# A change to a kernel

A Trainium2 kernel in Tile for eight cores. Each change is traced through the code before it is run; then its result is given, and at the end why.

## The inputs

From the reference program:

~~~python
kernel_name = 'mk_adaln_d1_jaxref_r8_25ebad'
~~~

The reference program's inputs, by name, type and shape, before any split over the cores:

~~~text
L0_attn_hidden_states: bfloat16 [8, 256, 256]
L0_attn_Wq: bfloat16 [256, 256]
L0_attn_Wk: bfloat16 [64, 256]
L0_attn_Wv: bfloat16 [64, 256]
L0_attn_Wo: bfloat16 [256, 256]
L0_ffn_gate_w: bfloat16 [16, 256]
L0_ffn_expert_bias: bfloat16 [16]
L0_ffn_w1: bfloat16 [16, 256, 176]
L0_ffn_w2: bfloat16 [16, 176, 256]
L0_ffn_w3: bfloat16 [16, 256, 176]
L0_ffn_sw1: bfloat16 [256, 352]
L0_ffn_sw2: bfloat16 [352, 256]
L0_ffn_sw3: bfloat16 [256, 352]
L0_c: bfloat16 [8, 256]
L0_wmod: bfloat16 [256, 1536]
~~~

## The kernel

This version passes the check below.

~~~python
import numpy as np
import ml_dtypes
import concourse.bass as bass
from concourse import mybir
from concourse.libnrt import PhysicalAddress, get_dma_mask_from_physical, logical_to_physical_core_id
BF = mybir.dt.bfloat16
F32 = mybir.dt.float32
AF = mybir.ActivationFunctionType
OP = mybir.AluOpType
AX = mybir.AxisListType
EIGHT = ("core_a", "core_b", "hbm")
def input_shard_spec():
    return {
        "L0_attn_hidden_states": (EIGHT, None, None),
        "L0_c": (EIGHT, None),
    }
def _rope_tables():
    inv = (1.0 / np.float32(1000000.0) ** (np.arange(0, 32, 2, dtype=np.float32) / np.float32(32))).astype(np.float32)
    fr = np.arange(256, dtype=np.float32)[:, None] * inv[None, :]
    cos = np.concatenate([np.cos(fr), np.cos(fr)], 1)
    sin = np.concatenate([-np.sin(fr), np.sin(fr)], 1)
    t = np.stack([cos, sin], 1).astype(np.float32)
    return np.ascontiguousarray(t.reshape(2, 128, 2, 32).transpose(1, 0, 2, 3).reshape(128, 128)).astype(ml_dtypes.bfloat16)
NEG = -30000.0
C_ID, C_MA, C_MB, C_B20, C_B21, C_L, C_F = range(7)
def _consts():
    c = np.zeros((128, 7, 128), np.float32)
    c[:, C_ID] = np.eye(128)
    r = np.arange(128) % 64
    w = np.arange(128)
    c[:, C_MA] = np.where(w[None] <= r[:, None], 0.0, NEG)
    c[:, C_MB] = np.where((w[None] >= r[:, None] + 1) & (w[None] <= r[:, None] + 64), 0.0, NEG)
    t = np.arange(128)
    b20 = np.zeros((128, 128))
    b20[t[64:], t[64:] - 64] = 1
    b20[:64, 0] = 1
    b21 = np.zeros((128, 128))
    b21[t[:64], t[:64] + 64] = 1
    b21[64:, 0] = 1
    c[:, C_B20] = b20
    c[:, C_B21] = b21
    c[:, C_L, 127] = 1
    c[:, C_F, 0] = 1
    return c.reshape(128, 7 * 128).astype(ml_dtypes.bfloat16)
def kernel(tc, ins, outs):
    nc = tc.nc
    out = outs[0]
    x_d = ins["L0_attn_hidden_states"]
    c_d = ins["L0_c"]
    V, S, G, T, SP = nc.vector, nc.scalar, nc.gpsimd, nc.tensor, nc.sync
    const_d = nc.inline_tensor(_consts(), name="k_consts")
    rope_d = nc.inline_tensor(_rope_tables(), name="k_rope")
    with tc.sbuf_pool(name="sb", bufs=1) as sb, tc.psum_pool(name="ps", bufs=1) as pp:
        def bank(n, shape, dt=F32, name="bank"):
            return pp.tile(shape, dt, tag=f"b{n}", name=name)
        def t(shape, dt, name):
            return sb.tile(shape, dt, name=name, tag=name)
        with tc.manual_schedule(engines={ET.PE, ET.Activation, ET.DVE, ET.Pool, ET.SP}):
            _body(tc, nc, ins, out, t, bank, sb, const_d, rope_d)
ET = mybir.EngineType
def _body(tc, nc, ins, out, t, bank, sb, const_d, rope_d):
    x_d = ins["L0_attn_hidden_states"]
    c_d = ins["L0_c"]
    V, S, G, T, SP = nc.vector, nc.scalar, nc.gpsimd, nc.tensor, nc.sync
    S.preload_act_table_set("exp_and_others")
    cT = t([128, 2], BF, "cT")
    G.dma_start(out=cT[:], in_=c_d[0].rearrange("(p j) -> p j", p=128))
    wz = t([128, 512], BF, "wz")
    V.memset(wz[:], 0.0)
    x = t([128, 2, 256], BF, "x")
    SP.dma_start(out=x[:], in_=x_d[0].rearrange("(t p) f -> p t f", p=128))
    wq = t([128, 2, 256], BF, "wq")
    S.dma_start(out=wq[:], in_=ins["L0_attn_Wq"][:, :].rearrange("(t p) f -> p t f", p=128))
    wmod = t([128, 2, 1536], BF, "wmod")
    wmod_v = ins["L0_wmod"][:, :].rearrange("(p j) f -> p j f", p=128)
    SP.dma_start(out=wmod[:, :, 0:512], in_=wmod_v[:, :, 0:512])
    wkv = t([128, 256], BF, "wkv")
    S.dma_start(out=wkv[0:64, :], in_=ins["L0_attn_Wk"][:, :])
    SP.dma_start(out=wkv[64:128, :], in_=ins["L0_attn_Wv"][:, :])
    rope = t([128, 2, 2, 32], BF, "rope")
    SP.dma_start(out=rope[:], in_=rope_d[:, :].rearrange("p (a b c) -> p a b c", a=2, b=2))
    idt = t([128, 128], BF, "idt")
    idn = idt[:]
    G.memset(idn, 0.0)
    G.affine_select(out=idn, in_=idn, compare_op=OP.not_equal, fill=1.0, base=0, pattern=[[-1, 128]], channel_multiplier=1)
    cen = t([128, 128], BF, "cen")
    G.tensor_copy(cen[:], idn)
    for p0 in (64, 96):
        G.tensor_scalar(cen[p0:p0 + 32, p0:p0 + 32], idt[p0:p0 + 32, p0:p0 + 32], -1.0 / 32, None, OP.add)
    con = t([128, 7, 128], BF, "con")
    SP.dma_start(out=con[:], in_=const_d[:, :].rearrange("p (a b) -> p a b", a=7))
    SP.dma_start(out=wmod[:, :, 512:1536], in_=wmod_v[:, :, 512:1536])
    wo = t([128, 2, 256], BF, "wo")
    SP.dma_start(out=wo[:], in_=ins["L0_attn_Wo"][:, :].rearrange("(t p) f -> p t f", p=128))
    gw = t([16, 256], BF, "gw")
    SP.dma_start(out=gw[:], in_=ins["L0_ffn_gate_w"][:, :])
    eb = t([128, 16], BF, "eb")
    SP.dma_start(out=eb[:], in_=ins["L0_ffn_expert_bias"][:].unsqueeze(0).to_broadcast([128, 16]))
    sw13 = t([128, 2, 2, 384], BF, "sw13")
    G.memset(sw13[:, :, :, 352:384], 0.0)
    SP.dma_start(out=sw13[:, 0, :, 0:352], in_=ins["L0_ffn_sw1"][:, :].rearrange("(j p) f -> p j f", p=128))
    SP.dma_start(out=sw13[:, 1, :, 0:352], in_=ins["L0_ffn_sw3"][:, :].rearrange("(j p) f -> p j f", p=128))
    w13 = t([128, 2, 2, 16, 176], BF, "w13")
    for m, nm_ in ((0, "L0_ffn_w1"), (1, "L0_ffn_w3")):
        v = ins[nm_][:, :, :].rearrange("e (j p) i -> j p e i", p=128)
        for j in range(2):
            SP.dma_start(out=w13[:, m, j], in_=v[j])
    sw2 = t([128, 3, 256], BF, "sw2")
    SP.dma_start(out=sw2[:, 0:2], in_=ins["L0_ffn_sw2"][0:256, :].rearrange("(t p) d -> p t d", p=128))
    SP.dma_start(out=sw2[0:96, 2], in_=ins["L0_ffn_sw2"][256:352, :])
    w2 = t([128, 22, 256], BF, "w2")
    w2v = ins["L0_ffn_w2"][:, :, :].rearrange("e i d -> (e i) d").rearrange("(p t) d -> p t d", p=128)
    SP.dma_start(out=w2[:], in_=w2v)
    vn = t([128, 2, 2, 33], BF, "vn")
    g3 = t([128, 25, 256], BF, "g3")
    cmp = t([128, 2, 4, 4], F32, "cmp")
    mhalf = t([128, 1], F32, "mhalf")
    G.memset(mhalf[:], -0.5)
    st = t([128, 2, 6], F32, "st")
    mv = t([128, 2, 2], F32, "mv")
    ve = t([128, 2], F32, "ve")
    rs = t([128, 2], F32, "rs")
    std = t([128, 2], BF, "std")
    xc = t([128, 2, 256], BF, "xc")
    th = t([128, 2], F32, "th")
    S.activation(th[:], cT[:], AF.Tanh, scale=0.5)
    ch = t([128, 2], F32, "ch")
    scf = t([128, 2], F32, "scf")
    sc = t([128, 3, 2], BF, "sc")
    res = t([128, 2, 2], F32, "res")
    for tt in range(2):
        V.bn_stats(st[:, tt], x[:, tt])
    V.tensor_scalar(ch[:], cT[:], 0.5, None, OP.mult)
    V.scalar_tensor_tensor(scf[:], th[:], 1.0, ch[:], OP.add, OP.mult)
    for tt in range(2):
        V.bn_aggr(mv[:, tt], st[:, tt])
    V.tensor_copy(sc[:, 0], scf[:])
    for tt in range(2):
        V.tensor_scalar(xc[:, tt], x[:, tt], mv[:, tt, 0:1], None, OP.subtract)
    G.tensor_scalar(ve[:], mv[:, :, 1], 1e-5, None, OP.add)
    G.tensor_tensor(rs[:], ve[:], mhalf[:, 0:1].to_broadcast([128, 2]), OP.pow)
    G.tensor_tensor(std[:], ve[:], rs[:], OP.mult)
    G.tensor_tensor(res[:, 0], scf[:], sc[:, 0], OP.subtract)
    G.tensor_copy(sc[:, 1], res[:, 0])
    G.tensor_tensor(res[:, 1], res[:, 0], sc[:, 1], OP.subtract)
    G.tensor_copy(sc[:, 2], res[:, 1])
    rsq = t([128, 2], F32, "rsq")
    G.tensor_tensor(rsq[:], rs[:], rs[:], OP.mult)
    G.memset(vn[:, :, :, 32:33], 1.0)
    ind = t([128, 4], BF, "ind")
    G.memset(ind[:], 0.0)
    for h in range(4):
        G.memset(ind[32 * h:32 * h + 32, h:h + 1], 1.0)
    wqkvT = t([128, 2, 384], BF, "wqkvT")
    warm_ps = bank(3, [128, 512], name="warm_ps")
    def warm0(n):
        for _ in range(n):
            T.matmul(warm_ps[:], wz[:, 0:128], wz[:], start=True, stop=True)
    warm0(5)
    wps = bank(1, [128, 2, 256], BF, name="wT_ps")
    wps2 = bank(6, [128, 2, 128], name="wT2_ps")
    for j in range(2):
        for ot in range(2):
            T.transpose(wps[:, j, ot * 128:(ot + 1) * 128], wq[:, ot, j * 128:(j + 1) * 128], idn)
    S.copy(wqkvT[:, :, 0:256], wps[:])
    S.preload_act_table_set("sqrt_and_others")
    warm0(1)
    hps = []
    def xtrans(tt):
        ps = [bank(n, [128, 128], BF, name="hT_ps") for n in ((2, 7), (3, 5))[tt]]
        hps.append(ps)
        for j in range(2):
            T.transpose(ps[j][:], xc[:, tt, j * 128:(j + 1) * 128], idn)
    mps = bank(0, [128, 512], name="mod_ps")
    for n in (2, 3, 0, 1):
        for k in range(2):
            T.matmul(mps[:, n:n + 1], wmod[:, k, n * 128:(n + 1) * 128], sc[:, 0, k:k + 1], start=(k == 0), stop=(k == 1))
    xtrans(0)
    for j in range(2):
        T.matmul(wps2[:, j], wkv[:, j * 128:(j + 1) * 128], cen[:], start=True, stop=True)
    xtrans(1)
    sab = t([128, 2], BF, "sab")
    ca1 = t([128, 2], F32, "ca1")
    V.tensor_scalar(ca1[:], mps[:, 2:4], 1.0, None, OP.add)
    V.tensor_copy(sab[:], mps[:, 0:2])
    hT = t([128, 2, 256], BF, "hT")
    for tt in range(2):
        for j in range(2):
            V.tensor_scalar(hT[:, j, tt * 128:(tt + 1) * 128], hps[tt][j][:], ca1[:, j:j + 1], None, OP.mult)
        if tt == 0:
            V.tensor_copy(wqkvT[:, :, 256:384], wps2[:])
    for z in range(2):
        T.matmul(mps[0:1, 128 + z * 128: 256 + z * 128], std[:, z:z + 1], idn, start=True, stop=True, skip_group_check=True)
    stdr = t([1, 256], BF, "stdr")
    S.copy(stdr[:], mps[0:1, 128:384])
    bps = [bank(1, [1, 256], name="bias_ps"), bank(6, [1, 128], name="bias2_ps")]
    biasr = t([1, 384], BF, "biasr")
    for z, (lo, hi) in enumerate(((0, 256), (256, 384))):
        for j in range(2):
            T.matmul(bps[z][:], sab[:, j:j + 1], wqkvT[:, j, lo:hi], start=(j == 0), stop=(j == 1))
    V.tensor_copy(biasr[:, 0:256], bps[0][:])
    S.copy(biasr[:, 256:384], bps[1][:])
    qps = []
    for tt in range(2):
        qps.append(bank(4 + tt, [128, 384], name="qkv_ps"))
    def qkv(tt, j):
        T.matmul(qps[tt][:], hT[:, j, tt * 128:(tt + 1) * 128], wqkvT[:, j], start=(j == 0), stop=False)
    def shift(tt):
        T.matmul(qps[tt][:], stdr[:, tt * 128:(tt + 1) * 128], biasr[:], start=False, stop=True)
    qkv(0, 0)
    qkv(0, 1)
    qkv(1, 0)
    shift(0)
    qkv(1, 1)
    shift(1)
    qcp = []
    def qkvc(tt, gs=(0, 1, 2)):
        if 0 in gs:
            qcp.append(bank(2 + tt, [128, 3, 128], name="qkvc_ps"))
        ps = qcp[tt]
        for g in gs:
            for j in range(2):
                T.matmul(ps[:, g], wqkvT[:, j, g * 128:(g + 1) * 128], hT[:, j, tt * 128:(tt + 1) * 128], start=(j == 0), stop=False)
            T.matmul(ps[:, g], biasr[:, g * 128:(g + 1) * 128], stdr[:, tt * 128:(tt + 1) * 128], start=False, stop=True)
    sqT = t([128, 2, 3, 128], BF, "sqT")
    s2p = [bank((7, 1)[tt], [128, 12], name="s2_ps") for tt in range(2)]
    def square(tt):
        S.activation(sqT[:, tt], qcp[tt][:], AF.Square)
    def s2mm(tt):
        for g in range(3):
            T.matmul(s2p[tt][:, 4 * g:4 * g + 4], sqT[:, tt, g], ind[:], start=True, stop=True)
    qf = t([128, 2, 12, 32], BF, "qf")
    for tt in range(2):
        S.activation(qf[:, tt].rearrange("p h d -> p (h d)"), qps[tt][:], AF.Identity, scale=rs[:, tt:tt + 1])
    qkvc(0)
    square(0)
    qkvc(1, (0, 1))
    s2mm(0)
    qkvc(1, (2,))
    m23 = bank(6, [128, 16], name="mod2_ps")
    m2 = m23[:, 0:12].rearrange("p (j n) -> p j n", j=4)
    m3 = m23[:, 12:16]
    for j in range(4):
        for k in range(2):
            base = (512, 640, 1280, 1408)[j]
            T.matmul(m2[:, j], wmod[:, k, base: base + 128], sc[:, :, k], start=(k == 0), stop=(k == 1))
    for n in range(4):
        for k in range(2):
            base = 768 + n * 128
            T.matmul(m3[:, n:n + 1], wmod[:, k, base: base + 128], sc[:, 0, k:k + 1], start=(k == 0), stop=(k == 1))
    gas = t([128, 4], F32, "gas")
    gaf = t([128, 6], F32, "gaf")
    gb = t([128, 2, 256], F32, "gb")
    def floor_mag(eng, dst, g, shape, name):
        ab = t(shape, F32, name + "_ab")
        sn = t(shape, F32, name + "_sn")
        eng.tensor_scalar(ab[:], g[:], 0.25, -0.25, OP.max, OP.add)
        eng.tensor_scalar(sn[:], g[:], -0.25, None, OP.min)
        eng.tensor_tensor(ab[:], ab[:], sn[:], OP.add)
        eng.tensor_scalar(sn[:], g[:], 0.0, 0.5, OP.is_ge, OP.mult)
        eng.tensor_tensor(dst, ab[:], sn[:], OP.add)
    sps = [None] * 4
    def masks(i):
        sp = sps[i] = bank(i, [128, 4, 128], name="s_ps")
        T.matmul(sp[:, 1:4], idn, con[:, C_MB].unsqueeze(1).to_broadcast([128, 3, 128]), start=True, stop=False, skip_group_check=True)
        T.matmul(sp[:, 0], idn, con[:, C_MA], start=False, stop=False, skip_group_check=True)
    masks(0)
    masks(2)
    ra = t([128, 2, 10, 32], BF, "ra")
    rb = t([128, 2, 10, 32], BF, "rb")
    rr = t([128, 2, 10, 32], BF, "rr")
    s1 = t([128, 2, 10], F32, "s1")
    mq = t([128, 2, 12], F32, "mq")
    G.memset(mq[:], 0.0)
    eps6 = t([128, 1], F32, "eps6")
    G.memset(eps6[:], 1e-6)
    sdq = t([128, 2, 12], F32, "sdq")
    var = t([128, 2, 12], F32, "var")
    rq = t([128, 2, 12], F32, "rq")
    nb = t([128, 2, 2], F32, "nb")
    qs = t([128, 2, 4, 128], BF, "qs")
    qkT = t([128, 4, 256], BF, "qkT")
    dga = t([128, 6, 128], BF, "dga")
    ones = t([128, 128], BF, "ones")
    G.memset(ones[:], 1.0)
    def rope_mul(eng, tt, a, e):
        n = e - a
        eng.tensor_tensor(ra[:, tt, a:e], qf[:, tt, a:e], rope[:, tt, 0].unsqueeze(1).to_broadcast([128, n, 32]), OP.mult)
        for z in range(2):
            eng.tensor_tensor(rb[:, tt, a:e, z * 16:(z + 1) * 16], qf[:, tt, a:e, (1 - z) * 16:(2 - z) * 16],
                              rope[:, tt, 1, z * 16:(z + 1) * 16].unsqueeze(1).to_broadcast([128, n, 16]), OP.mult)
    def rope_add(eng, tt, a, e):
        eng.tensor_tensor(rr[:, tt, a:e], ra[:, tt, a:e], rb[:, tt, a:e], OP.add)
    def stats(tt):
        V.tensor_reduce(s1[:, tt], rr[:, tt], AX.X, OP.add)
    def stats2(tt):
        V.scalar_tensor_tensor(mq[:, tt, 0:10], s1[:, tt], 1.0 / 32, s1[:, tt], OP.mult, OP.mult)
    def stats3(tt):
        V.scalar_tensor_tensor(var[:, tt], s2p[tt][:], rsq[:, tt:tt + 1], mq[:, tt], OP.mult, OP.subtract)
        S.activation(sdq[:, tt], var[:, tt], AF.Sqrt, bias=eps6[:], scale=1.0 / 32)
    def stats4(tt):
        V.reciprocal(rq[:, tt], sdq[:, tt])
    def qnorm(tt):
        V.tensor_tensor(qs[:, tt, 0:2].rearrange("p a (h d) -> p (a h) d", d=32), rr[:, tt, 0:8],
                        rq[:, tt, 0:8].unsqueeze(2).to_broadcast([128, 8, 32]), OP.mult)
    def knorm(tt, heads=(0, 1)):
        for a in heads:
            V.tensor_scalar(qs[:, tt, 2 + a].rearrange("p (r d) -> p r d", d=32), rr[:, tt, 8 + a].unsqueeze(1).to_broadcast([128, 4, 32]),
                            rq[:, tt, 8 + a:9 + a], nb[:, tt, a:a + 1], OP.mult, OP.add)
    qTp = {}
    def qktrans(tt):
        qTp[tt] = [bank(4 + tt, [128, 2, 128], BF, name="qkT_ps"), bank((7, 6)[tt], [128, 2, 128], BF, name="kT_ps")]
        for a in (0, 1, 3, 2):
            T.transpose(qTp[tt][a // 2][:, a % 2], qs[:, tt, a], idn)
    def qkcopy(tt):
        for lo, hi in ((0, 2), (2, 4)):
            (V.tensor_copy, S.copy)[tt](qkT[:, lo:hi, tt * 128:(tt + 1) * 128], qTp[tt][lo // 2][:])
    woT = [t([128, 256], BF, f"woT{j}") for j in range(2)]
    vw_ps = bank(7, [128, 4, 66], name="vw_ps")
    B = {(0, 0): C_ID, (0, 1): C_L, (1, 0): C_ID, (1, 1): C_F, (2, 0): C_B20, (2, 1): C_B21, (3, 0): C_F, (3, 1): C_ID}
    vw = t([128, 4, 66], BF, "vw")
    def emit_vw():
        for b in range(4):
            for tt in range(2):
                T.matmul(vw_ps[:, b], con[:, B[b, tt]], vn[:, tt].rearrange("p h d -> p (h d)"), start=(tt == 0), stop=(tt == 1))
        S.copy(vw[:], vw_ps[:])
    scl = 256.0 / (np.sqrt(32.0) * 30.0)
    x2 = t([128, 2, 256], F32, "x2")
    st2 = t([128, 2, 6], F32, "st2")
    mv2 = t([128, 2, 2], F32, "mv2")
    rs2 = t([128, 2], F32, "rs2")
    sd2 = t([128, 2], F32, "sd2")
    eps5 = t([128, 1], F32, "eps5")
    xh2 = t([128, 2, 2, 128], BF, "xh2")
    h2T = t([128, 2, 256], BF, "h2T")
    attT = t([128, 2, 256], BF, "attT")
    on = t([128, 4, 4, 32], BF, "on")
    ths, mxs, tms, prs, pTps, pTs, ops = ({} for _ in range(7))
    def scores(u):
        hf, i = divmod(u, 4)
        for b in (2 * hf, 2 * hf + 1):
            k0 = (0, 0, 64, 128)[b]
            for hh in range(2):
                T.matmul(sps[i][hh * 64:(hh + 1) * 64, b], qkT[32 * i:32 * i + 32, hh, 64 * b:64 * b + 64],
                         qkT[32 * i:32 * i + 32, 2 + hh, k0:k0 + 128], start=False, stop=True, skip_group_check=True,
                         tile_position=(32 * i, 64 * hh))
    def tanh(u):
        hf, i = divmod(u, 4)
        ths[u] = t([128, 2, 128], F32, f"th{u}")
        S.activation(ths[u][:], sps[i][:, 2 * hf:2 * hf + 2], AF.Tanh, scale=float(scl))
    def vmax(u):
        mxs[u] = t([128, 2], F32, f"mx{u}")
        V.tensor_reduce(mxs[u][:], ths[u][:], AX.X, OP.max)
    def vsub(u, eng=V):
        tms[u] = t([128, 2, 128], F32, f"tm{u}")
        eng.tensor_tensor(tms[u][:], ths[u][:], mxs[u][:].unsqueeze(2).to_broadcast([128, 2, 128]), OP.subtract)
    def exp(u):
        prs[u] = t([128, 2, 128], BF, f"pr{u}")
        S.activation(prs[u][:], tms[u][:], AF.Exp, scale=30.0)
    def ptrans(u):
        pTps[u] = bank(4 + u % 2, [128, 2, 128], BF, name="pT_ps")
        for b in range(2):
            T.transpose(pTps[u][:, b], prs[u][:, b], idn)
    def pcopy(u):
        pTs[u] = t([128, 2, 128], BF, f"pT{u}")
        if u in (3,):
            S.copy(pTs[u][:], pTps[u][:])
        else:
            V.tensor_copy(pTs[u][:], pTps[u][:])
    def pv(u):
        hf, i = divmod(u, 4)
        if u % 2 == 0:
            opp[u // 2] = bank(6 + u // 2 % 2, [128, 2, 2, 33], name="o_ps")
        ops[u] = opp[u // 2][:, u % 2]
        for b in range(2):
            for hh in range(2):
                T.matmul(ops[u][hh * 64:(hh + 1) * 64, b], pTs[u][:, b, hh * 64:(hh + 1) * 64], vw[:, 2 * hf + b, 33 * hh:33 * hh + 33],
                         start=True, stop=True, tile_position=(0, 64 * hh))
    rcs, opp = {}, {}
    def orecip(v):
        rcs[v] = t([128, 2, 2], F32, f"rc{v}")
        V.reciprocal(rcs[v][:], opp[v][:, :, :, 32])
    def omul(v):
        hf, i = divmod(2 * v, 4)
        V.tensor_tensor(on[:, 2 * hf:2 * hf + 2, i:i + 2].rearrange("p b i d -> p i b d"), opp[v][:, :, :, 0:32],
                        rcs[v][:].unsqueeze(3).to_broadcast([128, 2, 2, 32]), OP.mult)
    def post1a(tt):
        otp = bank((3, 1)[tt], [128, 2, 128], BF, name="oT_ps")
        for b in range(2):
            T.transpose(otp[:, b], on[:, 2 * tt + b].rearrange("p i d -> p (i d)"), idn)
        return otp
    def post1b(tt, otp):
        V.tensor_copy(attT[:, :, tt * 128:(tt + 1) * 128].rearrange("p h (b r) -> p b h r", b=2), otp[:].rearrange("p b (h r) -> p b h r", h=2))
    xps = []
    for tt in range(2):
        xps.append(None)
    def post2a(tt):
        xps[tt] = bank(2 + tt, [128, 256], name="wo_ps")
        T.matmul(xps[tt][:], idn, x[:, tt], start=True, stop=False)
    def post2(tt):
        for j in range(2):
            T.matmul(xps[tt][:], attT[:, j, tt * 128:(tt + 1) * 128], woT[j][:], start=False, stop=(j == 1))
    def bn2(tt):
        V.bn_stats(st2[:, tt], xps[tt][:])
        V.bn_aggr(mv2[:, tt], st2[:, tt])
    def warm(n, w=512, b=4):
        ps = bank(b, [128, 512], name="warm_ps")
        for w in (n if isinstance(n, tuple) else (w,) * n):
            T.matmul(ps[:, 0:w], wz[:, 0:128], wz[:, 0:w], start=True, stop=True)
    def rb_half(tt, z):
        V.tensor_tensor(rb[:, tt, 0:8, z * 16:(z + 1) * 16], qf[:, tt, 0:8, (1 - z) * 16:(2 - z) * 16],
                        rope[:, tt, 1, z * 16:(z + 1) * 16].unsqueeze(1).to_broadcast([128, 8, 16]), OP.mult)
    sb_ = t([128, 2], F32, "sb_")
    cb1 = t([128, 2], F32, "cb1")
    rope_mul(V, 0, 0, 8)
    rope_mul(G, 0, 8, 10)
    rope_add(V, 0, 0, 8)
    rope_add(G, 0, 8, 10)
    V.tensor_tensor(ra[:, 1, 0:8], qf[:, 1, 0:8], rope[:, 1, 0].unsqueeze(1).to_broadcast([128, 8, 32]), OP.mult)
    rope_mul(G, 1, 8, 10)
    rope_add(G, 1, 8, 10)
    rb_half(1, 0)
    rb_half(1, 1)
    stats(0)
    rope_add(V, 1, 0, 8)
    stats2(0)
    stats3(0)
    square(1)
    s2mm(1)
    masks(3)
    masks(1)
    stats(1)
    V.tensor_reduce(gas[:], m2, AX.X, OP.add)
    stats4(0)
    stats2(1)
    V.scalar_tensor_tensor(nb[:, 0], s1[:, 0, 8:10], -1.0 / 32, rq[:, 0, 8:10], OP.mult, OP.mult)
    S.activation(qs[:, 0, 3].rearrange("p (r d) -> p r d", d=32), rr[:, 0, 9].unsqueeze(1).to_broadcast([128, 4, 32]), AF.Identity,
                 bias=nb[:, 0, 1:2], scale=rq[:, 0, 9:10])
    stats3(1)
    S.preload_act_table_set("exp_and_others")
    qnorm(0)
    knorm(0, (0,))
    qktrans(0)
    stats4(1)
    V.scalar_tensor_tensor(nb[:, 1], s1[:, 1, 8:10], -1.0 / 32, rq[:, 1, 8:10], OP.mult, OP.mult)
    floor_mag(G, gaf[:, 0:4], gas, [128, 4], "ga")
    for tt in range(2):
        G.tensor_tensor(vn[:, tt, :, 0:32], qf[:, tt, 10:12], rq[:, tt, 10:12].unsqueeze(2).to_broadcast([128, 2, 32]), OP.mult)
        G.tensor_scalar(dga[:, tt], idn, gaf[:, tt:tt + 1], None, OP.mult)
    qkcopy(0)
    V.tensor_copy(sb_[:], m3[:, 0:2])
    V.tensor_scalar(cb1[:], m3[:, 2:4], 1.0, None, OP.add)
    gbb = t([128, 2], BF, "gbb")
    G.tensor_copy(gbb[:], gaf[:, 2:4])
    def dgates(lo, hi):
        for hb in range(lo, hi):
            G.tensor_scalar(dga[:, hb], idn, gaf[:, hb:hb + 1], None, OP.mult)
    for u in range(4):
        scores(u)
    qnorm(1)
    knorm(1)
    qktrans(1)
    tanh(0)
    tanh(1)
    vmax(0)
    qkcopy(1)
    emit_vw()
    vmax(1)
    vsub(0)
    vsub(1, G)
    wops = []
    def wo_trans(j):
        wops.append(bank(j, [128, 256], name="woT_ps"))
        for hb in range(2):
            T.matmul(wops[j][:, hb * 128:(hb + 1) * 128], wo[:, hb, j * 128:(j + 1) * 128], dga[:, hb], start=True, stop=True)
    def ln2(tt):
        S.activation(sd2[:, tt:tt + 1], mv2[:, tt, 1:2], AF.Sqrt, bias=eps5[:])
    hps2 = {}
    def h2trans(tt, js=(0, 1)):
        for j in (js if isinstance(js, tuple) else (js,)):
            hps2[tt, j] = bank(((0, 6), (6, 7))[tt][j], [128, 128], name="h2T_ps")
            T.matmul(hps2[tt, j][:], xh2[:, tt, j], dgr[:, tt], start=True, stop=True)
    def h2mod(tt):
        for j in range(2):
            o = h2T[:, j, tt * 128:(tt + 1) * 128]
            if j == tt:
                S.activation(o, hps2[tt, j][:], AF.Identity, bias=sb_[:, j:j + 1], scale=cb1[:, j:j + 1])
            else:
                V.tensor_scalar(o, hps2[tt, j][:], cb1[:, j:j + 1], sb_[:, j:j + 1], OP.mult, OP.add)
    for k in range(2, 7):
        tanh(k)
        exp(k - 2)
        ptrans(k - 2)
        if k in (4, 5):
            wo_trans(k - 4)
        if k == 2:
            scores(4)
            scores(5)
        if k in (3, 4):
            scores(k + 3)
        vmax(k)
        if k == 5:
            orecip(0)
        if 0 <= k - 3:
            pcopy(k - 3)
        if k == 5:
            omul(0)
        if 0 <= k - 3:
            pv(k - 3)
        vsub(k, G)
        if k == 4:
            V.reciprocal(gaf[:, 4:6], gbb[:])
    dgates(2, 6)
    G.memset(eps5[:], 1e-5)
    G.memset(cmp[:], 0.0)
    tanh(7)
    exp(5)
    ptrans(5)
    post2a(0)
    S.copy(woT[0][:], wops[0][:])
    vmax(7)
    orecip(1)
    pcopy(4)
    omul(1)
    pv(4)
    otp0 = post1a(0)
    vsub(7)
    exp(6)
    ptrans(6)
    S.copy(woT[1][:], wops[1][:])
    exp(7)
    S.preload_act_table_set("sqrt_and_others")
    pcopy(5)
    pv(5)
    post1b(0, otp0)
    ptrans(7)
    orecip(2)
    pcopy(6)
    omul(2)
    post2(0)
    pv(6)
    pcopy(7)
    pv(7)
    V.bn_stats(st2[:, 0], xps[0][:])
    orecip(3)
    V.bn_aggr(mv2[:, 0], st2[:, 0])
    omul(3)
    ln2(0)
    nb2 = t([128, 1], F32, "nb2")
    V.tensor_scalar(nb2[:], mv2[:, 0, 0:1], -1.0, None, OP.mult)
    gbp = bank(4, [128, 2, 256], name="gb_ps")
    for j in range(4):
        T.matmul(gbp[:, j // 2, (j % 2) * 128:(j % 2 + 1) * 128], ones[:], dga[:, 2 + j], start=True, stop=True)
    post2a(1)
    gps = bank(5, [128, 2, 16], BF, name="gT_ps")
    for j in range(2):
        T.transpose(gps[:, j], gw[:, j * 128:(j + 1) * 128], idn[0:16, 0:16])
    gT = t([128, 2, 16], BF, "gT")
    dgr = t([128, 2, 128], BF, "dgr")
    def rdiag(tt):
        if tt == 0:
            V.reciprocal(rs2[:, tt:tt + 1], sd2[:, tt:tt + 1])
        V.tensor_scalar(dgr[:, tt], idn, rs2[:, tt:tt + 1], None, OP.mult)
    S.activation(xh2[:, 0].rearrange("p j q -> p (j q)"), xps[0][:], AF.Identity, bias=nb2[:])
    rdiag(0)
    otp1 = post1a(1)
    h2trans(0)
    post1b(1, otp1)
    post2(1)
    S.copy(gT[:], gps[:])
    S.copy(gb[:], gbp[:])
    h2mod(0)
    bn2(1)
    S.preload_act_table_set("silu_and_others")
    ve2 = t([128, 1], F32, "ve2")
    G.tensor_scalar(ve2[:], mv2[:, 1, 1:2], 1e-5, None, OP.add)
    G.tensor_tensor(rs2[:, 1:2], ve2[:], mhalf[:], OP.pow)
    S.copy(x2[:, 0], xps[0][:])
    V.tensor_scalar(xh2[:, 1].rearrange("p j q -> p (j q)"), xps[1][:], mv2[:, 1, 0:1], None, OP.subtract)
    rdiag(1)
    V.tensor_copy(x2[:, 1], xps[1][:])
    order = [22, 23, 24] + list(range(22))
    pairs = [order[i:i + 2] for i in range(0, 25, 2)]
    NP = len(pairs)
    def lhs(m, j, ft):
        if ft < 22:
            return w13[:, m, j].rearrange("p e (q t) -> p (e q) t", t=22)[:, :, ft]
        lo = (ft - 22) * 128
        return sw13[:, m, j, lo:lo + 128]
    cwB = t([128, 256], BF, "cwB")
    ph = {}
    def gemm1a(p, m, q, j, lo, hi):
        if (p, m) not in ph:
            ph[p, m] = bank((4, 0, 2)[p % 3] + m, [128, 2, 256], name=("h1_ps", "h3_ps")[m])
        ft = pairs[p][q]
        T.matmul(ph[p, m][:, q, lo:hi], lhs(m, j, ft), h2T[:, j, lo:hi], start=(j == 0), stop=(j == 1), skip_group_check=True)
    def gemm1(p, ms=(0, 1), lo=0, hi=256, qs=(0, 1)):
        for m in ms:
            for q in qs:
                if q < len(pairs[p]):
                    for j in range(2):
                        gemm1a(p, m, q, j, lo, hi)
    sls, h3s = {}, {}
    def act1(p, lo=0, hi=256):
        n = len(pairs[p])
        if p not in sls:
            sls[p] = sb.tile([128, 2, 256], BF, name="sl", tag="sl", bufs=6)
            h3s[p] = sb.tile([128, 2, 256], BF, name="h3s", tag="h3s", bufs=6)
        S.activation(sls[p][:, 0:n, lo:hi], ph[p, 0][:, 0:n, lo:hi], AF.Silu)
        S.copy(h3s[p][:, 0:n, lo:hi], ph[p, 1][:, 0:n, lo:hi])
    def prod(p, eng=V):
        if 24 in pairs[p]:
            segs = [(ft, q, q + 1) for q, ft in enumerate(pairs[p])]
        else:
            segs = [(pairs[p][0], 0, len(pairs[p]))]
        for f0, q0, q1 in segs:
            eng.tensor_tensor(g3[:, f0:f0 + q1 - q0], sls[p][:, q0:q1], h3s[p][:, q0:q1], OP.mult)
    def cwmul(p):
        for q, ft in enumerate(pairs[p]):
            if ft < 22:
                (G if q == 0 and p in (3, 5, 7, 9) else V).tensor_tensor(g3[:, ft], g3[:, ft], cwB[:], OP.mult)
    pieces = [(0, 0, 256), (1, 0, 128), (1, 128, 256)]
    yps = [None] * 3
    cnt = [0] * 3
    def gemm2(p, z):
        tt, lo, hi = pieces[z]
        if yps[z] is None:
            yps[z] = bank((6, 7, 0)[z], [128, hi - lo], name="y_ps")
        for ft in pairs[p]:
            M = 96 if ft == 24 else 128
            rhs = w2[:, ft, lo:hi] if ft < 22 else sw2[0:M, ft - 22, lo:hi]
            T.matmul(yps[z][:], g3[0:M, ft, tt * 128:(tt + 1) * 128], rhs, start=(cnt[z] == 0), stop=(cnt[z] == 24))
            cnt[z] += 1
            if cnt[z] == 20 and tt == 1:
                T.matmul(yps[z][:], idn, x2g[:, tt, lo:hi], start=False, stop=False)
    every = [[t([128, 3 + g, 256], BF, f"every{tt}{g}") for g in range(2)] for tt in range(2)]
    for j in range(2):
        for m in range(2):
            gemm1a(0, m, 0, j, 0, 128)
    gemm1(0, hi=128, qs=(1,))
    gemm1(1, hi=128)
    h2trans(1)
    act1(0, hi=128)
    h2mod(1)
    act1(1, hi=128)
    gemm1(2, hi=128)
    x2g = t([128, 2, 256], BF, "x2g")
    G.tensor_tensor(x2g[:, 1], x2[:, 1], gb[:, 1], OP.mult)
    for j in range(2):
        for m in range(2):
            gemm1a(0, m, 0, j, 128, 256)
    lg = bank(6, [128, 2, 16], name="lg_ps")
    for tt in range(2):
        for j in range(2):
            T.matmul(lg[:, tt], h2T[:, j, tt * 128:(tt + 1) * 128], gT[:, j], start=(j == 0), stop=(j == 1))
    tg = t([128, 2, 16], F32, "tg")
    S.activation(tg[:], lg[:], AF.Tanh, scale=0.5)
    gemm1(0, lo=128, qs=(1,))
    act1(0, lo=128)
    gemm1(1, lo=128)
    act1(1, lo=128)
    gemm1(2, lo=128)
    act1(2)
    gemm1(3)
    act1(3)
    sg = t([128, 2, 16], F32, "sg")
    V.tensor_scalar(sg[:], tg[:], 0.5, 0.5, OP.mult, OP.add)
    sbi = t([128, 2, 16], F32, "sbi")
    V.tensor_tensor(sbi[:], sg[:], eb[:].unsqueeze(1).to_broadcast([128, 2, 16]), OP.add)
    gs = t([128, 2, 4], F32, "gs")
    V.tensor_reduce(gs[:], sbi[:].rearrange("p t (g e) -> p t g e", g=4), AX.X, OP.max)
    for g in range(4):
        if g > 0:
            V.tensor_tensor(cmp[:, :, g, 0:g], gs[:, :, 0:g], gs[:, :, g:g + 1].to_broadcast([128, 2, g]), OP.is_ge)
        if g < 3:
            V.tensor_tensor(cmp[:, :, g, g + 1:4], gs[:, :, g + 1:4], gs[:, :, g:g + 1].to_broadcast([128, 2, 3 - g]), OP.is_gt)
    rk = t([128, 2, 4], F32, "rk")
    V.tensor_reduce(rk[:], cmp[:], AX.X, OP.add)
    ng = t([128, 2, 4], F32, "ng")
    V.tensor_scalar(ng[:], rk[:], 1.5, -1e30, OP.is_ge, OP.mult)
    ms = t([128, 2, 16], F32, "ms")
    V.tensor_tensor(ms[:].rearrange("p t (g e) -> p t g e", g=4), sbi[:].rearrange("p t (g e) -> p t g e", g=4),
                    ng[:].unsqueeze(3).to_broadcast([128, 2, 4, 4]), OP.add)
    m8 = t([128, 2, 8], F32, "m8")
    sel = t([128, 2, 16], F32, "sel")
    for tt in range(2):
        V.max(m8[:, tt], ms[:, tt])
        V.tensor_scalar(sel[:, tt], ms[:, tt], m8[:, tt, 3:4], None, OP.is_ge)
    wu = t([128, 2, 16], F32, "wu")
    V.tensor_tensor(wu[:], sel[:], sg[:], OP.mult)
    ws = t([128, 2], F32, "ws")
    V.tensor_reduce(ws[:], wu[:], AX.X, OP.add)
    wr = t([128, 2], F32, "wr")
    V.reciprocal(wr[:], ws[:])
    cwx = t([128, 2, 16, 8], BF, "cwx")
    for tt in range(2):
        V.tensor_scalar(cwx[:, tt], wu[:, tt].unsqueeze(2).to_broadcast([128, 16, 8]), wr[:, tt:tt + 1], None, OP.mult)
    cw_ps = bank(7, [128, 256], name="cw_ps")
    prod(0, G)
    prod(1, G)
    for pair in every:
        for e in pair:
            G.memset(e[:], 0.0)
    for p in range(4, NP):
        gemm1(p)
        act1(p)
        if p >= 5:
            gemm2(p - 5, 0)
        if p == 5:
            for tt in range(2):
                T.matmul(cw_ps[:, tt * 128:(tt + 1) * 128], cwx[:, tt].rearrange("p e r -> p (e r)"), idn, start=True, stop=True)
            prod(2)
            V.tensor_copy(cwB[:], cw_ps[:])
            cwmul(1)
            cwmul(2)
            prod(3)
            cwmul(3)
        if p >= 6:
            prod(p - 2)
            cwmul(p - 2)
    for p in range(NP - 2, NP):
        prod(p)
        cwmul(p)
    for p in range(NP - 5, NP - 2):
        gemm2(p, 0)
    gemm2(0, 1)
    gemm2(1, 1)
    gemm2(NP - 2, 0)
    gemm2(2, 1)
    gemm2(3, 1)
    gemm2(NP - 1, 0)
    with tc.collective(replica_groups=[list(range(8))], shared_outs=[e[:] for pair in every for e in pair], sems=4) as cc:
        for z in range(2):
            mine = t([128, 256], BF, f"mine{z}")
            if z == 0:
                y0 = t([128, 256], F32, "y0")
                V.tensor_tensor(y0[:], yps[0][:], gb[:, 0], OP.mult)
                V.tensor_tensor(mine[:], y0[:], x2[:, 0], OP.add)
            else:
                for p in range(4, NP):
                    gemm2(p, 1)
                V.tensor_tensor(mine[:, 0:128], yps[1][:], gb[:, 0, 0:128], OP.mult)
                for p in range(NP):
                    gemm2(p, 2)
                V.tensor_tensor(mine[:, 128:256], yps[2][:], gb[:, 0, 128:256], OP.mult)
            rows = out[:, z * 128:(z + 1) * 128, :].rearrange("r p f -> p r f")
            SP.dma_start(out=rows[:, 0], in_=mine[:])
            for arm in tc.SwitchCoreId([ET.Pool]):
                rank = arm.logical % 8
                base = arm.logical - rank
                phys = [logical_to_physical_core_id(base + r, arm.node_id_4) for r in range(8)]
                masks = [get_dma_mask_from_physical(p, phys[0]) for p in phys]
                to = PhysicalAddress.from_phys(phys[0])
                if rank:
                    g, slot = (0, rank - 1) if rank < 4 else (1, rank - 4)
                    cc.remote_dma(every[z][g][:, slot], mine[:], remote_sem=cc.sems[2 * z + g], pid=to.pnc, routing_id=to.rid,
                                  dma_engine_mask=masks[rank])
                else:
                    if z == 0:
                        cc.wait_entry_barrier(synchronizes=[])
                    for g, (lo, hi) in enumerate(((1, 4), (4, 8))):
                        cc.wait_inc(cc.sems[2 * z + g], sum(bin(m).count("1") for m in masks[lo:hi]), acquire=[every[z][g][:]])
            for g, (lo, hi) in enumerate(((1, 4), (4, 8))):
                SP.dma_start(out=rows[:, lo:hi], in_=every[z][g][:])
~~~

## The check

Each version is built for the chip and then run in the instruction-level simulator with its race detector on. The run must end, and the outputs must be finite and agree with the reference within bounds. A version can fail by a data race, a semaphore race, a deadlock, NaN or inf, wrong values, a read of memory that it has not written, or a refusal by the build. The simulator fills memory that was never written with NaN and refuses most reads of bytes that still belong to an earlier tile. Tile gives a tile its slot at its first write; tiles of one tag take their slots in the order in which the code first writes them, while other ready work may be reordered; a deadlock over slots is found when the kernel is built.

## Change 1, to the kernel above

~~~diff
--- before.py
+++ after.py
@@ -465,6 +465,7 @@
     vmax(0)
     qkcopy(1)
     emit_vw()
+    warm((512, 512, 256))
     vmax(1)
     vsub(0)
     vsub(1, G)
@@ -508,6 +509,8 @@
         if 0 <= k - 3:
             pv(k - 3)
         vsub(k, G)
+        if k < 6:
+            warm((256,), b=7)
         if k == 4:
             V.reciprocal(gaf[:, 4:6], gbb[:])
     dgates(2, 6)
~~~

### Trace

1. The diff, hunk by hunk.
 - Hunk 1 adds `warm((512, 512, 256))` after `emit_vw()`. With the default `b=4` it creates a `[128, 512]` fp32 tile under tag `b4` and issues three matmuls into it, reading `wz`.
 - Hunk 2 adds `if k < 6: warm((256,), b=7)` inside `for k in range(2, 7)`, after `vsub(k, G)`. At k = 2, 3, 4 and 5 it makes a new `[128, 512]` fp32 tile under tag `b7` and issues one 256-column matmul into it.

2. Operand check. `wz` is a bf16 `[128, 512]` tile, written by `V.memset(wz[:], 0.0)` long before. The stationary operand is `wz[:, 0:128]`. Outputs are 512 or 256 fp32 columns, within the one-bank limit that the Trainium skill's PSUM page states. The tuple form is handled by `n if isinstance(n, tuple)`. `warm` is defined before both call sites. Each matmul has `start=True`, and nothing reads the results.

3. Hunk 1: is bank 4 free? Its previous tile is `qkT_ps` of `qktrans(0)`, `bank(4 + tt, ...)` with tt = 0. Its only reader is `qkcopy(0)` on VectorE, issued well before and dependent only on transposes earlier on the PE queue. `qktrans(1)` takes banks 5 and 6. The next user of tag `b4` is `ptrans(0)` at k = 2, which follows on the PE queue. The bank 4 tile of `warm` has no later accessor, so its slot comes free once its matmuls finish. Hunk 1 closes on `qkcopy(0)`.

4. Hunk 2, k = 2: who holds bank 7? It is `vw_ps`, written by `emit_vw` and read by `S.copy(vw[:], vw_ps[:])`. That copy stands ahead of `tanh(2)` on ScalarE and needs only earlier PE work. The warm tile gets the slot, writes, and has no reader.

5. k = 3 and k = 4. At k = 3, `pv(0)` has u = 0, so `opp[0] = bank(6 + 0 % 2)`, which is bank 6. At k = 4, `pv(1)` is odd and writes the second half of `opp[0]`, still bank 6. The bank 7 warm tiles on these trips follow only another warm tile. Both trips close.

6. k = 5. The order is `tanh(5)`, `exp(3)`, `ptrans(3)`, `wo_trans(1)`, `vmax(5)`, `orecip(0)`, `pcopy(2)`, `omul(0)`, `pv(2)`, `vsub(5, G)`, then `warm((256,), b=7)`. In `pv(2)`, u % 2 == 0, so `opp[1] = bank(6 + 1 % 2, ...)`: a new `o_ps` tile in bank 7, first written here. It takes the slot that the k = 4 warm tile leaves.
 The question is whether `opp[1]` is finished before the k = 5 warm tile needs the slot.
 - `pv(2)` fills only `opp[1][:, 0]`.
 - `pv(3)`, at k = 6, writes `opp[1][:, 1]`.
 - `orecip(1)` and `omul(1)`, after the loop, read the whole tile.
 The slot is therefore released only after `omul(1)`.

7. The cycle. The pool has `bufs=1`, so tag `b7` has one slot.
 - The k = 5 warm matmul waits for the release of `opp[1]`.
 - That release waits for `omul(1)`, which waits for `pv(3)`.
 - `pv(3)` is a PE instruction issued at k = 6, behind the warm matmul.
 `tc.manual_schedule(engines={ET.PE, ...})` names PE, which points to PE work staying in code order; the body of that call is not printed. Within tag `b7`, `opp[1]` is first written before the warm tile, so the warm tile cannot go first. PE then stands at the warm matmul while its release needs a later PE instruction. The cycle does not depend on timing.

8. Would k = 6 matter? The guard `k < 6` skips it, but the trip that opens the pair, k = 5, is still included. Later bank 7 users, such as `opp[3]` at `pv(6)` and `h2trans(1)`, lie behind the stuck point.

9. Weighing. Hunk 1 and the trips k = 2 to 4 close. The k = 5 warm asks for bank 7 between `pv(2)` and `pv(3)`, while the half-filled `opp[1]` occupies its only slot. A slot deadlock is found when the kernel is built, so it comes before any run. The one reservation is whether the scheduler could move `pv(3)` ahead of the blocked matmul, which manual ordering speaks against. The forecast is a deadlock.

Verdict before the run: it deadlocks (chance of passing: 4 in 100).

### Result

The version deadlocked.

~~~text
concourse.bass_interp.DeadlockException: Deadlock detected!
Tile warm_ps_561 (needed by I-562, InstMatmult from kernel.py::409) is waiting for a slot of tag 'b7' of pool 'ps' (bufs=1); all of that tag's slots are held by o_ps_554.
If the tiles on a line above must be live at the same time, raise bufs= for their tag or give some of them another tag.
Core 0, ins I-568, InstMatmult from kernel.py::363 deadlocked waiting for instruction I-562, InstMatmult from kernel.py::409 to start in instruction I-568
Core 0, ins I-569, InstMatmult from kernel.py::363 deadlocked waiting for instruction I-568, InstMatmult from kernel.py::363 to start in instruction I-569
Core 0, ins I-574, InstMatmult from kernel.py::377 deadlocked waiting for instruction I-569, InstMatmult from kernel.py::363 to start in instruction I-574
Core 0, ins I-575, InstMatmult from kernel.py::377 deadlocked waiting for instruction I-574, InstMatmult from kernel.py::377 to start in instruction I-575
Core 0, ins I-576, InstMatmult from kernel.py::377 deadlocked waiting for instruction I-575, InstMatmult from kernel.py::377 to start in instruction I-576
Core 0, ins I-591, InstMatmult from kernel.py::363 deadlocked waiting for instruction I-577, InstMatmult from kernels/tile_own_a
~~~

## Trying a fix

Steps 6 and 7 hold: `warm_ps_561` is the k = 5 warm tile, `o_ps_554` is `opp[1]`, and I-562 precedes `pv(3)`. That trip needs a bank without a half-filled pair; tag `b6` qualifies, because `omul(0)` precedes it and `pv(4)` reuses it only later.

~~~diff
--- before.py
+++ after.py
@@ -511,5 +511,5 @@
         vsub(k, G)
         if k < 6:
-            warm((256,), b=7)
+            warm((256,), b=7 if k < 5 else 6)
         if k == 4:
             V.reciprocal(gaf[:, 4:6], gbb[:])
~~~

The k = 5 warm tile now waits for `orecip(0)` and `omul(0)`, whose PE inputs `pv(0)` and `pv(1)` are already issued. `opp[1]` keeps `b7` until `omul(1)`, so `pv(3)` can run. The new tenant has no reader, and `opp[2]` follows it in `b6`. Trips 2 to 4 stay before `opp[1]`. A second fault hidden by the deadlock is the small remaining risk. Chance of passing: 95 in 100.

The patched version passed the check.

The passing run confirms that the slot cycle is gone and that no second fault stood behind it in the check; the patched version was not run on a chip. The patch cures the fault and keeps all four trips. The k = 5 matmul now waits on PE for `omul(0)`, which frees bank 6. Guarding that trip away would also mend it, at the price of one warm matmul.

## Why change 1 failed

The rule is that with `bufs=1` a tag has one slot, which comes free only after the last use of its tile; a PE instruction that waits for it must not stand ahead of a PE instruction which that last use needs. The pool's `bufs=1` and the message give the slot count. Before the change, nothing on PE asked for tag `b7` between `pv(2)` and `pv(3)`, so the second half of `opp[1]` was always reached.

On a chip. The build stops while the instructions are being ordered, so no program exists and nothing reaches a chip.

The trace in hindsight. Steps 6 and 7 decided it, and both hold: u = 2 gives 6 + 2 // 2 % 2 = 7, while u = 0 and u = 1 give bank 6.

Step 7 rested on `manual_schedule`, whose body is not printed, for PE keeping code order. The result settles that doubt: I-568, the first transpose of `ptrans(4)`, waits for I-562 to start, and I-574, the first matmul of `pv(3)`, waits behind it through I-569. That hunk 1 and the trips k = 2 to 4 close, as steps 3 to 5 say, agrees with the patched version, which passed with them unchanged.

To carry over. When filler matmuls are added on a PSUM tag with `bufs=1` under a manual schedule, list for each loop trip which tile of that tag is still partly written or unread, and check that every PE instruction which its release needs comes before the filler in PE's order.
